# A change to a kernel

A Trainium2 kernel in raw Bass. Each change is traced through the code before it is run; then its result is given, and at the end why.

## The inputs

From the reference program:

~~~python
kernel_name = 'mk_gps_d1_gnn_r8_82fce6'
~~~

The reference program's inputs, by name, type and shape:

~~~text
x: float32 [6250, 256]
src: int32 [106250]
dst: int32 [106250]
edge_attr_16: float32 [106250, 16]
L0_gnn_W1: float32 [256, 256]
L0_gnn_att_src1: float32 [8, 32]
L0_gnn_att_dst1: float32 [8, 32]
L0_gnn_W_e1: float32 [16, 256]
L0_gnn_att_e1: float32 [8, 32]
L0_gnn_b1: float32 [256]
L0_gnn_W2: float32 [256, 256]
L0_gnn_att_src2: float32 [8, 32]
L0_gnn_att_dst2: float32 [8, 32]
L0_gnn_W_e2: float32 [16, 256]
L0_gnn_att_e2: float32 [8, 32]
L0_gnn_b2: float32 [256]
L0_mix_W_qkv: float32 [256, 768]
L0_mix_b_qkv: float32 [768]
L0_mix_W_out: float32 [256, 256]
L0_mix_b_out: float32 [256]
L0_ffn_router_w1: float32 [256, 128]
L0_ffn_router_b1: float32 [128]
L0_ffn_router_w2: float32 [128, 6]
L0_ffn_router_b2: float32 [6]
L0_ffn_expert_w1: float32 [6, 256, 256]
L0_ffn_expert_b1: float32 [6, 256]
L0_ffn_expert_w2: float32 [6, 256, 256]
L0_ffn_expert_b2: float32 [6, 256]
L0_ffn_expert_w3: float32 [6, 256, 256]
L0_ffn_expert_b3: float32 [6, 256]
~~~

## The kernel

This version passes the check below. Parts that the changes do not touch are left out, as marked.

~~~python
from contextlib import ExitStack
import numpy as np
import concourse.bass as bass
from concourse import mybir
F32 = mybir.dt.float32
BF16 = mybir.dt.bfloat16
I32 = mybir.dt.int32
U32 = mybir.dt.uint32
ALU = mybir.AluOpType
ACT = mybir.ActivationFunctionType
AX = mybir.AxisListType
P = 128
N = 6250
# ... lines 14 to 18 left out
NEXP = 6
NB = 50
NP = NB * P
GT = P // H
NG = -(-E // (P * GT))
# ... lines 24 to 28 left out
WIN = P + 1
BIG = 1e38
# ... lines 31 to 33 left out
CH = 2 * P
NCH = NP // CH
TH = (N - NEXP) // P + NEXP
TT = 2 * TH
NR = -(-N // P)
MW = 2 * F + 16
# ... lines 40 to 46 left out
def build(nc, x, src_t, dst_t, dst_g, first_row, last_row, edge_b, W1, as1, ad1, We1, ae1, b1, W2, as2, ad2, We2,
          ae2, b2, Wqkv, bqkv, Wout, bout, rw1, rb1, rw2, rb2, ew1, eb1, ew2, eb2, ew3, eb3, out):
    with ExitStack() as top:
# ... lines 50 to 56 left out
        conv = nc.dram_tensor("conv", (NP, F), F32).ap()
# ... lines 58 to 60 left out
        same = sb("same", [P, NG, P + 1], BF16)
# ... lines 62 to 70 left out
        row_iota = sb("row_iota", [P, P])
# ... lines 72 to 87 left out
        node = nc.dram_tensor("node", (NP, MW), F32).ap()
        mid = nc.dram_tensor("mid", (NP, MW), F32).ap()
# ... lines 90 to 93 left out
        who = sb("who", [P, TT], I32)
        owner = sb("owner", [1, TT + 6], I32)
# ... lines 96 to 98 left out
def prepare(nc, sb, pb, sem, v):
    ident, sep, same = v["ident"], v["sep"], v["same"]
    begins, ends_sep, ends_same, fix_rows = v["begins"], v["ends_sep"], v["ends_same"], v["fix_rows"]
    src_sb, rel, islast, first_sb = v["src_sb"], v["rel"], v["islast"], v["first_sb"]
    row_iota, hsel = v["row_iota"], v["hsel"]
    wext, wedge, gbias = v["wext"], v["wedge"], v["gbias"]
    wq, bq, vw, bvw, cst = v["wq"], v["bq"], v["vw"], v["bvw"], v["cst"]
    with ExitStack() as ctx:
        def tmp(name, shape, dt=F32):
            return sb(name, shape, dt, ctx)
# ... lines 109 to 149 left out
        load(first_b[:], v["first_row"].broadcast_to((P, T)))
        load(last_b[:], v["last_row"].broadcast_to((P, T)))
# ... lines 152 to 155 left out
        for k in range(GT):
            load(dg[H * k:H * k + H], v["dst_g"][:, k, :].unsqueeze(0).broadcast_to((H, NG, P)))
        for l in range(2):
            W, a_s, a_d, W_e, a_e = ((v[f"{n}{l + 1}"]) for n in ("W", "as", "ad", "We", "ae"))
            load(wext[:, :, l, 0:F], W.rearrange("(a p) f -> p a f", p=P))
            for j, a in enumerate((a_s, a_d, a_e)):
                load(att[:, 3 * l + j, :], a.rearrange("(a h) c -> a (h c)", a=1).broadcast_to((P, F)))
# ... lines 163 to 168 left out
        load(bq[:], bqkv[:, 0:F].broadcast_to((P, F)))
        load(wv[:], Wqkv[:, 2 * F:3 * F].rearrange("(a p) f -> p a f", p=P))
        load(wo[:], v["Wout"].rearrange("(a p) f -> p a f", p=P))
        load(bo[:], v["bout"].rearrange("(a f) -> a f", a=1).broadcast_to((P, F)))
# ... lines 173 to 183 left out
        def _(pool):
            nc.gpsimd.iota(pcol[:], pattern=[[0, 1]], base=0, channel_multiplier=1).then_inc(s_iota, 1)
            nc.gpsimd.iota(irow[:], pattern=[[1, P]], base=0, channel_multiplier=0).then_inc(s_iota, 1)
            nc.gpsimd.iota(ihead[:].rearrange("p a (h c) -> p a h c", c=C), pattern=[[4, 2], [1, 4], [0, C]],
# ... lines 188 to 193 left out
            nc.gpsimd.tensor_scalar(sep[:], same[:], BIG, -BIG, ALU.mult, ALU.add).then_inc(s_sep, 1)
        @block.vector
        def _(vec):
# ... lines 197 to 201 left out
            nc.vector.tensor_copy(row_iota[:], irow[:])
# ... lines 203 to 206 left out
            nc.vector.tensor_scalar(ident[:], row_iota[:], bitsf[:, 3:4], None, ALU.is_equal)
            nc.vector.tensor_scalar(bmask[:], row_iota[:, 0:H], bitsf[:, 2:3], None, ALU.is_equal)
# ... lines 209 to 213 left out
            nc.vector.memset(same[:, :, 0:1], 0.0)
            nc.vector.memset(same[:, :, P:P + 1], 0.0)
# ... lines 216 to 220 left out
            nc.vector.tensor_tensor(same[:, :, 1:P], dg[:, :, 1:P], dg[:, :, 0:P - 1], ALU.is_equal).then_inc(s_same, 1)
            vec.drain()
            nc.vector.tensor_single_scalar(ends_sep[:], begins[:], -BIG, ALU.mult)
            nc.vector.tensor_scalar(ends_same[:], begins[:], -1.0, 1.0, ALU.mult, ALU.add)
            for l in range(2):
                for j, to in ((0, wext[:, :, l, F:F + H]), (1, wext[:, :, l, F + H:ROW])):
                    nc.vector.tensor_tensor(prod[:], wext[:, :, l, 0:F],
                                            att[:, 3 * l + j, :].unsqueeze(1).broadcast_to((P, 2, F)), ALU.mult)
# ... lines 229 to 235 left out
                nc.vector.tensor_tensor(wedge[:, l], we_h[:, l, :].unsqueeze(1).broadcast_to((P, H, H)),
                                        bmask[:].unsqueeze(2).broadcast_to((P, H, H)), ALU.mult)
# ... lines 238 to 268 left out
def blocks(nc, sb, pb, sem, v):
# ... lines 270 to 272 left out
    with ExitStack() as ctx:
        def tmp(name, shape, dt=F32):
            return sb(name, shape, dt, ctx)
# ... lines 276 to 313 left out
        def run(eng, step):
# ... lines 315 to 322 left out
        def _(sp):
            sp.dma_start(wk[:], v["Wqkv"][:, F:2 * F].rearrange("(a p) f -> p a f", p=P)).then_inc(s["w_in"], 16)
            sp.dma_start(bk[:], v["bqkv"].rearrange("(a f) -> a f", a=1)[:, F:2 * F].broadcast_to((P, F))).then_inc(s["w_in"], 16)
# ... lines 326 to 328 left out
            def fetch(n, q):
                sp.wait_ge(s["xn"], n + 1)
                sp.dma_start(xb[:, q], x[bass.ds(n * CH, CH), :].rearrange("(b p) f -> p b f", p=P)).then_inc(s[f"x{q}"], 16)
            with sp.Fori(0, NCH // 2) as i:
                fetch(2 * i, 0)
                fetch(2 * i + 1, 1)
            fetch(NCH - 1, 0)
        @block.gpsimd
        def _(pool):
            nc.gpsimd.iota(inode[:], pattern=[[P, NB]], base=0, channel_multiplier=1).then_inc(s["mask"], 1)
            with pool.Fori(0, NCH) as n:
                pool.wait_ge(s["mv"], n + 1)
                nc.gpsimd.tensor_tensor(rstd[:], epsb[:], cst[:, 0:1].broadcast_to((P, 2)), ALU.pow).then_inc(s["rstd"], 1)
            pool.wait_ge(s["fin"], 1)
            nc.gpsimd.tensor_tensor(inv[:], norm[:], cst[:, 1:2].broadcast_to((P, 2)), ALU.pow).then_inc(s["finp"], 1)
        @block.vector
        def _(vec):
# ... lines 346 to 378 left out
            def centre(n):
                vec.wait_ge(s["k"], n + 1)
                nc.vector.tensor_tensor(kc[:], ps_k[:].rearrange("p (b f) -> p b f", b=2),
                                        bk[:].unsqueeze(1).broadcast_to((P, 2, F)), ALU.add).then_inc(s["kc"], 1)
            def keys(n, q):
# ... lines 384 to 386 left out
                nc.vector.reciprocal(inv[:], inv[:])
                vec.drain()
                nc.vector.tensor_tensor(inv[:], inv[:], nmask[:, bass.ds(2 * n, 2)], ALU.mult)
# ... lines 390 to 405 left out
            run(vec, step)
# ... lines 407 to 414 left out
            nc.vector.reciprocal(inv[:], inv[:])
# ... lines 416 to 428 left out
        def _(act):
# ... lines 430 to 443 left out
            def rows(n, q, h):
# ... lines 445 to 451 left out
                act.dma_start(table[bass.ds(n * CH, CH), :].rearrange("(b p) f -> p b f", p=P), row[:, q]
# ... lines 453 to 463 left out
            run(act, step)
# ... lines 465 to 467 left out
        def _(pe):
# ... lines 469 to 511 left out
            pe.sem_inc(s["row"], 1)
            pe.wait_ge(s["setup"], 1)
            turns(0, 0)
            run(pe, step)
            sums(NCH - 1, (NCH - 1) % 4, end=True)
            pe.wait_ge(s["fin"], 2)
            pe.wait_ge(s["rowc"], NCH)
            for b in range(2):
                for a in range(2):
                    nc.tensor.transpose(ps_end[:, b * F + a * P:b * F + a * P + P], kxs[:, a, b * P:b * P + P], ident[:])
            for a in range(2):
                nc.tensor.transpose(ps_k[0:1, a * P:a * P + P], kxs[:, a, F:F + 1], ident[:])
            for b in range(2):
                op = nc.tensor.matmul(ps_row[0][0:1, 0:F], bv2[:, b:b + 1], wvo[:, b, :], start=(b == 0), stop=(b == 1))
            op.then_inc(s["fins"], 1)
            pe.wait_ge(s["fin"], 3)
            for a in range(2):
                for b in range(2):
                    nc.tensor.matmul(turn[:, a * F:a * F + F], kxT[:, b, a * P:a * P + P], vw[:, b, :],
                                     start=(b == 0), stop=False)
                op = nc.tensor.matmul(turn[:, a * F:a * F + F], ksT[:, a * P:a * P + P], bvwk[:], start=False, stop=True)
            op.then_inc(s["fins"], 1)
def edges(nc, sb, pb, sem, v):
    layer = v["layer"]
    ident, acc, sep, same, ends = v["ident"], v["acc"], v["sep"], v["same"], v["ends"]
    parts, src_sb, rel, islast = v["parts"], v["src_sb"], v["rel"], v["islast"]
    first_sb, row_iota, wedge = v["first_sb"], v["row_iota"], v["wedge"]
    table = v["table"][layer]
    with ExitStack() as ctx:
        def tmp(name, shape, dt=F32):
            return sb(f"e{layer}_{name}", shape, dt, ctx)
        idx = tmp("idx", [P, 2, GT], I32)
        rows = [tmp(f"rows{q}", [P, GT, ROW]) for q in range(2)]
        win = tmp("win", [P, 2, GT, H])
        eattr = tmp("eattr", [P, 2, 2, P])
        hot = tmp("hot", [P, 2, GT, WIN])
        hotT = tmp("hotT", [P, 4, P])
        sepg = tmp("sepg", [P, P + 1], BF16)
        al = tmp("al", [P, P])
        lr = tmp("lr", [P, P])
# ... lines 552 to 565 stand in the diff
        s = {n: sem(f"e{layer}_{n}", ctx) for n in names}
        s_on = sem(f"e{layer}_on", ctx)
        ctx.callback(clear_semaphores, nc, [*s.values(), s_on])
        block = ctx.enter_context(nc.Block())
        def plain(eng):
            eng.wait_ge(s_on, 1)
        @block.sync
        def _(sp):
            first = [sp.alloc_register(f"e{layer}_sp{k}") for k in range(GT)]
            def fetch(g, q):
                sp.wait_ge(s["scores"], g + 1)
                plain(sp)
                sp.reg_load(first, first_sb[0:1, bass.ds(g * GT, GT)])
                for k in range(GT):
                    at = sp.snap(first[k], min_val=0, max_val=N)
                    sp.dma_start(win[:, q, k, :], table[bass.ds(at, P), F + H:ROW]).then_inc(s[f"win{q}"], 16)
                sp.dma_start(eattr[:, q], v["edge_b"][:, bass.ds(g * 2, 2), :]).then_inc(s[f"eattr{q}"], 16)
            with sp.Fori(0, NG // 2) as i:
                for q in range(2):
                    fetch(2 * i + q, q)
        @block.gpsimd
        def _(pool):
            pool.sem_inc(s_on, 1)
            def gather(g, q):
                pool.wait_ge(s["idx"], g + 1)
                for k in range(GT):
                    pool.wait_ge(s["msg"], 16 * g + k + 1)
                    pool.nop(nofuse=True)
                    nc.gpsimd.indirect_dma_start(
                        out=rows[q][:, k, :], out_offset=None, in_=table,
                        in_offset=bass.IndirectOffsetOnAxis(ap=idx[:, q, k:k + 1], axis=0)).then_inc(s[f"rows{q}"], 16)
            with pool.Fori(0, NG // 2) as i:
                for q in range(2):
# ... lines 599 to 611 stand in the diff
                if k == 0:
                    vec.wait_ge(s["probT"], g + 1)
                vec.wait_ge(s["sum"], 16 * g + 16 + k - 3)
                nc.vector.tensor_tensor(
                    msg[:, k % 4, :].rearrange("p (h c) -> p h c", c=C),
                    rows[q][:, k, 0:F].rearrange("p (h c) -> p h c", c=C),
                    ps_pr[q][:, H * k:H * k + H].unsqueeze(2).broadcast_to((P, H, C)), ALU.mult).then_inc(s["msg"], 1)
            def indices(g, q):
                nc.vector.tensor_copy(idx[:, q, :], src_sb[:, bass.ds(g * GT, GT)]).then_inc(s["idx"], 1)
            def leaky(g, q, i, more=True):
                vec.wait_ge(s[f"rows{q}"], 256 * i + 256)
                if more:
                    indices(g + 2, q)
                vec.wait_ge(s["scores"], g + 3)
                plain(vec)
                nc.vector.tensor_tensor(al[:].rearrange("p (k h) -> p k h", h=H),
                                        ps_al[:, 0:P].rearrange("p (k h) -> p k h", h=H), rows[q][:, :, F:F + H], ALU.add)
                vec.drain()
                nc.vector.scalar_tensor_tensor(lr[:], al[:], 0.2, al[:], ALU.mult, ALU.max).then_inc(s["leaky"], 1)
            def highest(g):
                nc.vector.tensor_copy(sepg[:], sep[:, bass.ds(g, 1), :].rearrange("p a b -> p (a b)"))
                vec.drain()
                vec.wait_ge(s["turned"], g + 1)
                nc.vector.tensor_tensor_scan(peak[:], sepg[:, 0:P], ps_al[:, P:2 * P], -BIG, ALU.add, ALU.max)
                vec.drain()
            def less_highest(g):
                nc.vector.tensor_tensor_scan(seg[:, ::-1], sepg[:, 1:P + 1][:, ::-1], peak[:, ::-1], -BIG, ALU.add, ALU.max)
# ... lines 639 to 670 stand in the diff
                        highest(n)
# ... lines 672 to 703 stand in the diff
            step(NG - 2, 0, NG // 2 - 1, ahead=False)
            step(NG - 1, 1, NG // 2 - 1, softmax=False, ahead=False)
        @block.scalar
        def _(act):
            first = [act.alloc_register(f"e{layer}_act{k}") for k in range(GT)]
# ... lines 709 to 717 stand in the diff
                plain(act)
                nc.scalar.activation(acc[:, :, bass.ds(at[k], P)], ps_sum[k % 4][:, :, 0:P], ACT.Copy).then_inc(s["window"], 1)
                nc.scalar.activation(parts[:, bass.ds(g * GT + k, 1)].rearrange("p t a b -> p (t a) b"),
                                     ps_sum[k % 4][:, :, 0:P + 1:P], ACT.Copy).then_inc(s["taken"], 1)
            def step(g, q, softmax=True, ahead=True):
                act.reg_load(first, first_sb[0:1, bass.ds(g * GT, GT)])
                at = [act.snap(first[k], min_val=0, max_val=N) for k in range(GT)]
                for k in range(GT):
                    window(g, k, at)
# ... lines 727 to 733 stand in the diff
            act.sem_inc(s["taken"], 4)
# ... lines 735 to 741 stand in the diff
                step(2 * i, 0)
                step(2 * i + 1, 1)
            step(NG - 2, 0, ahead=False)
            step(NG - 1, 1, softmax=False, ahead=False)
        @block.tensor
        def _(pe):
            def turn_hot(g, q, r):
                pe.wait_ge(s["hot"], 4 * g + r + 1)
                for k in range(4):
                    op = nc.tensor.transpose(ps_hot[:, k * P:k * P + P], hot[:, q, 4 * r + k, 0:P], ident[:])
                op.then_inc(s["hotT"], 1)
            def scores(g, q, r, i):
                if r == 0:
                    if not isinstance(g, int) or g > 0:
                        pe.wait_ge(s["less"], g)
                    pe.wait_ge(s[f"win{q}"], 256 * i + 256)
                    pe.wait_ge(s[f"eattr{q}"], 16 * i + 16)
                    for a in range(2):
                        nc.tensor.matmul(ps_al[:, 64 * a:64 * a + 64], eattr[:, q, a, :],
                                         wedge[:, layer].rearrange("p b h -> p (b h)"), start=(a == 0), stop=False,
                                         skip_group_check=True)
                pe.wait_ge(s["hotTc"], 4 * g + r + 1)
                for k in range(4):
                    m = H * (4 * r + k)
                    op = nc.tensor.matmul(ps_al[:, m:m + H], hotT[:, k, :], win[:, q, 4 * r + k, :], start=False,
                                          stop=(r == 3 and k == 3), skip_group_check=True)
                if r == 3:
                    op.then_inc(s["scores"], 1)
            def turn_alpha(g):
                pe.wait_ge(s["leaky"], g + 1)
                nc.tensor.transpose(ps_al[:, P:2 * P], lr[:], ident[:]).then_inc(s["turned"], 1)
            def turn_prob(g, q):
                pe.wait_ge(s["prob"], g + 1)
                nc.tensor.transpose(ps_pr[q][:, 0:P], prob[:], ident[:]).then_inc(s["probT"], 1)
            def total(g, q, k):
                pe.wait_ge(s["msg"], 16 * g + 32 + k + 1)
                pe.wait_ge(s["taken"], 16 * g + k + 1)
                for a in range(2):
                    op = nc.tensor.matmul(ps_sum[k % 4][:, a, 0:WIN], msg[:, k % 4, a * P:a * P + P], hot[:, q, k, :],
# ... lines 781 to 813 left out
def join(nc, sb, pb, sem, v):
    layer, acc, ends, parts = v["layer"], v["acc"], v["ends"], v["parts"]
    ident, hsel, wext, gbias, fix_rows = v["ident"], v["hsel"], v["wext"], v["gbias"], v["fix_rows"]
    begins, sep, same = v["begins"], v["ends_sep"], v["ends_same"]
# ... lines 818 to 821 left out
    with ExitStack() as ctx:
        def tmp(name, shape, dt=F32):
            return sb(f"j{layer}_{name}", shape, dt, ctx)
# ... lines 825 to 828 left out
        ex, weight = fwd, mx
# ... lines 830 to 837 left out
        ps = [pb(f"j{layer}_{q}", [P, 512], ctx) for q in range(4)]
        ps_row = [[pb(f"j{layer}_row{q}{k}", [P, 512], ctx) for k in range(2)] for q in range(2)]
        names = ("pick", "picked", "less", "ex", "weight", "inv", "spread", "taken", "total", "hT", "row", "rowc",
# ... lines 841 to 845 left out
        def _(sp):
            def store(n, q):
                sp.wait_ge(s["rowc"], n + 3)
                sp.dma_start(result[bass.ds(n * CH, CH), :].rearrange("(b p) f -> p b f", p=P), row[:, q]
# ... lines 850 to 855 left out
        def _(pool):
            pool.wait_ge(s["out0"], 16 * (HALF + 1))
            pool.wait_ge(s["out1"], 16 * HALF)
            for f in range(NFIX):
                n = min(P, T - f * P)
                pool.wait_ge(s["fixc"], f + 1)
                nc.gpsimd.indirect_dma_start(
                    out=result, out_offset=bass.IndirectOffsetOnAxis(ap=fix_rows[0:n, f:f + 1], axis=0),
# ... lines 864 to 866 left out
        def _(pe):
            def pick(what, f):
# ... lines 869 to 871 left out
                for k in range(4):
                    m = H * (4 * f + k)
                    op = nc.tensor.matmul(ps[f][0:H, 2 * NG * k:2 * NG * k + 2 * NG], ident[:, m:m + H], ends[:, :, :, what],
                                          start=True, stop=True, skip_group_check=True)
                op.then_inc(s["pick"], 1)
            def spread(of, half, f, bank):
                nc.tensor.matmul(ps[bank][:, 0:Q], hsel[0:H, half, :], of[:, f * Q:f * Q + Q], start=True, stop=True
# ... lines 879 to 931 left out
        def _(act):
            def entries(t):
                return t.rearrange("p (g f k e) -> p f k g e", g=NG, f=4, k=4)
            def picked(what, f):
                act.wait_ge(s["pick"], 4 * what + f + 1)
                nc.scalar.activation(entries((mx, sm)[what][:])[:, f],
                                     ps[f][0:H, 0:Q].rearrange("p (k g e) -> p k g e", k=4, e=2), ACT.Copy
                                     ).then_inc(s["picked"], 1)
            def biased(n, q):
                act.wait_ge(s["row"], n + 1)
                act.wait_ge(s["on"], 1)
                for h in range(2):
                    op = nc.scalar.activation(hT[:, q, h, :], acc[:, h, bass.ds(n * CH, CH)], FUNC,
# ... lines 945 to 965 left out
            act.wait_ge(s["less"], 1)
            nc.scalar.activation(ex[:], top[:], ACT.Exp).then_inc(s["ex"], 1)
# ... lines 968 to 980 left out
        def _(vec):
            vec.wait_ge(s["picked"], 4)
            nc.vector.tensor_tensor_scan(fwd[:], sep[0:H, 0:L], mx[:], -BIG, ALU.add, ALU.max)
            vec.drain()
            nc.vector.tensor_tensor_scan(top[:, ::-1], sep[0:H, 1:L + 1][:, ::-1], fwd[:, ::-1], -BIG, ALU.add, ALU.max)
            vec.drain()
            nc.vector.tensor_tensor(top[:], mx[:], top[:], ALU.subtract).then_inc(s["less"], 1)
            vec.wait_ge(s["picked"], 8)
            vec.wait_ge(s["ex"], 1)
            nc.vector.tensor_tensor(weight[:], ex[:], sm[:], ALU.mult)
# ... lines 991 to 993 left out
            nc.vector.tensor_tensor_scan(fwd[:], same[0:H, 0:L], weight[:], 0.0, ALU.mult, ALU.add)
            vec.drain()
            nc.vector.tensor_tensor_scan(top[:, ::-1], sep[0:H, 1:L + 1][:, ::-1], fwd[:, ::-1], -BIG, ALU.add, ALU.max)
# ... lines 997 to 999 left out
            nc.vector.reciprocal(inv[:], inv[:]).then_inc(s["inv"], 1)
            for half in range(2):
                for f in range(4):
                    vec.wait_ge(s["spread"], 4 * half + f + 1)
                    nc.vector.tensor_tensor(
                        a[:, f * Q:f * Q + Q].rearrange("p (t e) -> p t e", e=2),
                        ps[f][:, 0:Q].rearrange("p (t e) -> p t e", e=2),
                        parts[:, f * Q // 2:f * Q // 2 + Q // 2, half, :], ALU.mult).then_inc(s["taken"], 1)
                vec.drain()
                nc.vector.tensor_tensor_scan(b[:], same[:, 0:L], a[:], 0.0, ALU.mult, ALU.add)
# ... lines 1010 to 1012 left out
                nc.vector.tensor_tensor_scan(a[:, ::-1], same[:, 1:L + 1][:, ::-1], b[:, ::-1], 0.0, ALU.mult, ALU.add)
# ... lines 1014 to 1016 left out
            for half in range(2):
                for f in range(2):
                    vec.wait_ge(s["spread"], 8 + 2 * half + f + 1)
                    op = nc.vector.tensor_tensor(total[:, half, f * Q:f * Q + Q], total[:, half, f * Q:f * Q + Q],
                                                 ps[2 * half + f][:, 0:Q], ALU.mult)
# ... lines 1022 to 1032 left out
def front(nc, sb, pb, sem, v):
    ident, cst, wq, bq, vw, bvw, kvw = (v[k] for k in ("ident", "cst", "wq", "bq", "vw", "bvw", "kvw"))
    logits, x, conv, node = (v[k] for k in ("logits", "x", "conv", "node"))
    ew, eb, eb3 = v["ew"], v["eb"], v["eb3b"]
    with ExitStack() as ctx:
        def tmp(name, shape, dt=F32):
            return sb("f_" + name, shape, dt, ctx)
# ... lines 1040 to 1070 left out
        later += [(eb3[:], v["eb3"].rearrange("(a e) f -> a e f", a=1).broadcast_to((P, NEXP, F)))]
        small = [(rw1[:], v["rw1"].rearrange("(a p) f -> p a f", p=P)),
                 (rb1[:], v["rb1"].rearrange("(p b) -> p b", b=1)), (rw2[:], v["rw2"]),
                 (rb2[:], v["rb2"].rearrange("(a f) -> a f", a=1).broadcast_to((P, NEXP)))]
# ... lines 1075 to 1078 left out
        def _(sp):
            def step(n, i, k):
# ... lines 1081 to 1083 left out
                if there(n + 2):
                    q, at = (k + 2) % 2, (n + 2) * CH
                    sp.wait_ge(s["base"], n + 3)
                    sp.dma_start(xb[:, q], x[bass.ds(at, CH), :].rearrange("(b p) f -> p b f", p=P)).then_inc(s[f"x{q}"], 16)
                    sp.dma_start(cb[:, q], conv[bass.ds(at, CH), :].rearrange("(b p) f -> p b f", p=P)).then_inc(s[f"c{q}"], 16)
                if there(n - 1):
                    sp.wait_ge(s["x2"], n)
                    sp.dma_start(node[bass.ds((n - 1) * CH, CH), 0:F].rearrange("(b p) f -> p b f", p=P), x2[:, (k - 1) % 4]
                                 ).then_inc(s[f"x2{(k - 1) % 4}"], 16)
                    sp.wait_ge(s["yn"], n)
                    sp.dma_start(node[bass.ds((n - 1) * CH, CH), F:2 * F].rearrange("(b p) f -> p b f", p=P), yn[:, (k - 1) % 2]
# ... lines 1095 to 1103 left out
        def _(pool):
            def step(n, i, k):
                m, q, u = n + 2, (k + 2) % 2, (k + 2) % 4
                if there(m):
                    pool.wait_ge(s["eps"], m + 1)
                    nc.gpsimd.tensor_tensor(rstd[:, 0], eps[:, 0], cst[:, 0:1].broadcast_to((P, 2)), ALU.pow).then_inc(s["rstd"], 1)
                if there(n + 1):
                    pool.wait_ge(s["qss"], n + 2)
                    nc.gpsimd.tensor_tensor(qs[:, 4:6], qs[:, 2:4], cst[:, 1:2].broadcast_to((P, 2)), ALU.pow).then_inc(s["qsr"], 1)
                if there(m):
# ... lines 1114 to 1116 left out
                    elif m >= 4:
# ... lines 1118 to 1123 left out
                    nc.gpsimd.tensor_tensor(x2[:, u], x2[:, u], bvw[:].unsqueeze(1).broadcast_to((P, 2, F)), ALU.add
                                            ).then_inc(s["base"], 1)
                if there(n):
                    pool.wait_ge(s["eps2"], n + 1)
                    nc.gpsimd.tensor_tensor(rstd[:, 1], eps[:, 1], cst[:, 0:1].broadcast_to((P, 2)), ALU.pow).then_inc(s["rstd2"], 1)
            run_chunks(pool, step)
        @block.vector
        def _(vec):
# ... lines 1132 to 1144 left out
            def step(n, i, k):
# ... lines 1146 to 1151 left out
                if there(n + 1):
                    vec.wait_ge(s["q"], n + 2)
                    nc.vector.tensor_tensor(qc[:], ps_q[:].rearrange("p (b f) -> p b f", b=2),
                                            bq[:].unsqueeze(1).broadcast_to((P, 2, F)), ALU.add).then_inc(s["qc"], 1)
                if there(n - 2):
                    vec.wait_ge(s["lg"], n - 1)
                    nc.vector.tensor_tensor(logits[:, bass.ds(2 * n - 4, 2), :],
                                            ps_r[:, CH:CH + 2 * NEXP].rearrange("p (b e) -> p b e", b=2),
                                            rb2[:].unsqueeze(1).broadcast_to((P, 2, NEXP)), ALU.add).then_inc(s["lgc"], 1)
# ... lines 1161 to 1169 left out
                if there(n + 1):
# ... lines 1171 to 1173 left out
                    nc.vector.reciprocal(qs[:, 6:8], qs[:, 0:2])
# ... lines 1175 to 1180 left out
                    nc.vector.reciprocal(qs[:, 4:6], qs[:, 4:6])
# ... lines 1182 to 1198 left out
        def _(act):
            def turned(ps, to, wait, at, done):
                act.wait_ge(s[wait], at)
                nc.scalar.activation(to, ps[:].rearrange("p (a m) -> p a m", a=2), ACT.Copy).then_inc(s[done], 1)
# ... lines 1203 to 1228 left out
        def _(pe):
            def turn(of, ps, done):
                for a in range(2):
                    for b in range(2):
                        op = nc.tensor.transpose(ps[:, a * CH + b * P:a * CH + b * P + P], of[:, b, a * P:a * P + P], ident[:])
# ... lines 1234 to 1287 left out
def dispatch(nc, sb, pb, sem, v):
    row_iota, logits, node = v["row_iota"], v["logits"], v["node"]
    who, owner = v["who"], v["owner"]
    RING = 3
    NQ = -(-NR // 4)
    with ExitStack() as ctx:
        def tmp(name, shape, dt=F32):
            return sb("d_" + name, shape, dt, ctx)
        prob = tmp("prob", [P, NB, NEXP])
# ... lines 1297 to 1321 left out
        it = tmp("it", [1, 2, TH], I32)
        itf = tmp("itf", [1, 2, TH])
        past = tmp("past", [1, 2, TH, NEXP - 1])
        ownf = tmp("ownf", [1, 2, TH])
        spared = v["acc"][:].rearrange("p a n -> p (a n)")
        lane = spared[:, 0:RING * 8 * P].rearrange("p (q c l) -> p q c l", q=RING, l=P)
        tile, scaled = (spared[:, at:at + RING * 4 * TT].rearrange("p (q b j t) -> p q b j t", q=RING, b=4, j=2)
                        for at in (4096, 8192))
        empty = tmp("empty", [P, 2, TH])
# ... lines 1331 to 1333 left out
        s_iota, s_less, s_ex, s_gap, s_e, s_sel, s_ps, s_hot, s_scaled, s_used, s_who, s_weight, s_stored = (
            sem("d_" + n, ctx) for n in ("iota", "less", "ex", "gap", "e", "sel", "ps", "hot", "scaled", "used", "who",
# ... lines 1336 to 1340 left out
        def _(sp):
            sp.wait_ge(s_weight, 1)
            sp.dma_start(node.rearrange("(b p) f -> p b f", p=P)[:, :, 2 * F:MW], weight[:]).then_inc(s_stored, 16)
            sp.wait_ge(s_stored, 16)
        @block.gpsimd
        def _(pool):
            nc.gpsimd.iota(pcol[:], pattern=[[0, 1]], base=0, channel_multiplier=1).then_inc(s_iota, 1)
            nc.gpsimd.iota(nodei[:], pattern=[[P, NB]], base=1, channel_multiplier=1).then_inc(s_iota, 1)
            nc.gpsimd.iota(it[:], pattern=[[TH, 2], [1, TH]], base=0, channel_multiplier=0).then_inc(s_iota, 1)
        @block.scalar
        def _(act):
            act.wait_ge(s_less, 1)
            nc.scalar.activation(prob[:], logits[:], ACT.Exp).then_inc(s_ex, 1)
            act.wait_ge(s_gap, 1)
            nc.scalar.activation(a2[:], a1[:], ACT.Exp).then_inc(s_e, 1)
# ... lines 1356 to 1364 left out
        def _(pe):
# ... lines 1366 to 1372 left out
            for c in range(NQ):
                pe.wait_ge(s_scaled, c + 1)
                for b in range(of_chunk(c)):
                    for j in range(2):
                        op = nc.tensor.matmul(ps_who[j][:, 0:TH], lane[:, c % RING, 2 * b + j, :], scaled[:, c % RING, b, j, :],
# ... lines 1378 to 1380 left out
        def _(vec):
            def wide(col):
                return col.unsqueeze(2).broadcast_to((P, NB, NEXP))
            def choose(of, j):
# ... lines 1385 to 1388 left out
                nc.vector.tensor_tensor(cand[:], cand[:], desc[:].unsqueeze(1).broadcast_to((P, NB, NEXP)), ALU.mult)
# ... lines 1390 to 1404 left out
            nc.vector.tensor_scalar(desc[:], row_iota[:, 0:NEXP], -1.0, float(NEXP), ALU.mult, ALU.add)
            vec.drain()
            nc.vector.memset(goes[:, :, 0:1], 0.0)
            nc.vector.tensor_scalar(below[:], row_iota[:], pcolf[:, 0:1], None, ALU.is_gt)
# ... lines 1409 to 1413 left out
            nc.vector.tensor_reduce(a1[:], prob[:], AX.X, ALU.add)
            vec.drain()
            nc.vector.reciprocal(a1[:], a1[:])
            vec.drain()
            nc.vector.tensor_tensor(prob[:], prob[:], wide(a1[:]), ALU.mult)
            vec.drain()
            choose(prob, 0)
            nc.vector.scalar_tensor_tensor(rest[:], sel[:, 0], -2.0, prob[:], ALU.mult, ALU.add)
# ... lines 1422 to 1430 left out
            nc.vector.reciprocal(weight[:, :, 0], a1[:])
# ... lines 1432 to 1446 left out
            for j in range(2):
                nc.vector.tensor_tensor_scan(ends[:, j], ones[:, 0:NEXP], tilesf[:, j], float(j * TH), ALU.mult, ALU.add)
# ... lines 1449 to 1460 left out
            for j in range(2):
                nc.vector.tensor_tensor(pos[:, j], pos[:, j], tilesf[:, j].unsqueeze(2).broadcast_to((P, NEXP, NB)), ALU.add)
# ... lines 1463 to 1468 left out
            vec.drain()
            nc.vector.tensor_copy(place[:], placef[:])
            vec.drain()
            by_block = place[:].rearrange("p j b -> p b j")
            nc.vector.tensor_single_scalar(half[:, 0], by_block, P - 1, ALU.bitwise_and)
            nc.vector.tensor_single_scalar(half[:, 1], by_block, 7, ALU.logical_shift_right)
            vec.drain()
            nc.vector.tensor_copy(halff[:], half[:])
            vec.drain()
            for c in range(NQ):
                n, q, at = of_chunk(c), c % RING, 4 * c
                if c >= RING:
                    vec.wait_ge(s_used, c - RING + 1)
                nc.vector.tensor_tensor(
                    tile[:, q, 0:n],
                    row_iota[:, 0:TT].rearrange("p (j t) -> p j t", j=2).unsqueeze(1).broadcast_to((P, n, 2, TH)),
                    halff[:, 1, at:at + n, :].unsqueeze(3).broadcast_to((P, n, 2, TH)), ALU.is_equal)
                nc.vector.tensor_tensor(
                    lane[:, q, 0:2 * n, :], row_iota[:].unsqueeze(1).broadcast_to((P, 2 * n, P)),
                    halff[:, 0, at:at + n, :].rearrange("p b j -> p (b j)").unsqueeze(2).broadcast_to((P, 2 * n, P)),
                    ALU.is_equal).then_inc(s_hot, 1)
            for j in range(2):
                nc.vector.tensor_tensor(past[:, j], itf[:, j].unsqueeze(2).broadcast_to((1, TH, NEXP - 1)),
                                        ends[0:1, j, 0:NEXP - 1].unsqueeze(1).broadcast_to((1, TH, NEXP - 1)), ALU.is_ge)
            vec.drain()
            nc.vector.tensor_reduce(ownf[:], past[:], AX.X, ALU.add)
            nc.vector.memset(owner[:, TT:TT + 6], 0)
            vec.drain()
            nc.vector.tensor_copy(owner[:, 0:TT], ownf[:].rearrange("p j t -> p (j t)"))
            vec.wait_ge(s_who, 1)
            for j in range(2):
                nc.vector.tensor_scalar(empty[:, j], ps_who[j][:, 0:TH], 0.0, pcolf[:, 1:2], ALU.is_equal, ALU.mult)
            vec.drain()
            for j in range(2):
                nc.vector.scalar_tensor_tensor(empty[:, j], ps_who[j][:, 0:TH], -1.0, empty[:, j], ALU.add, ALU.add)
            vec.drain()
            nc.vector.tensor_copy(who[:], empty[:].rearrange("p j t -> p (j t)"))
def experts(nc, sb, pb, sem, v):
    ident, node, mid, out = v["ident"], v["node"], v["mid"], v["out"]
# ... lines 1508 to 1514 stand in the diff
        y = tmp("y", [P, RY, MW])
        z = tmp("z", [P, AHEAD, MW])
        w = tmp("w", [P, 2, 2, 2, F])
        yT = tmp("yT", [P, 2, 2, P])
        h1 = tmp("h1", [P, 2, P])
        h2 = tmp("h2", [P, 2, P])
        raw = tmp("raw", [P, F])
        ps_y = [pb(f"x_y{q}", [P, 512], ctx) for q in range(2)]
        ps_1 = [pb(f"x_1{q}", [P, 512], ctx) for q in range(2)]
        ps_2 = [pb(f"x_2{q}", [P, 512], ctx) for q in range(2)]
        ps_3 = [pb(f"x_3{q}", [P, 512], ctx) for q in range(2)]
        names = ("y0", "y1", "y2", "y3", "y4", "y5", "put0", "put1", "put2", "put3", "put4", "put5", "z", "pad",
                 "yt", "ytc", "h1", "h1c", "h2", "h2c", "o", "oc", "w", "on")
        s = {n: sem("x_" + n, ctx) for n in names}
        block = ctx.enter_context(nc.Block())
        @block.sync
        def _(sp):
            sp.wait_ge(s["on"], 1)
            for to, width in ((mid, MW), (out, F)):
                sp.dma_start(to[NP - P:NP, :], z[:, 0, 0:width]).then_inc(s["pad"], 16)
                sp.dma_start(to[N:NP - P, :], z[0:NP - P - N, 0, 0:width]).then_inc(s["pad"], 16)
        @block.gpsimd
        def _(pool):
            nc.gpsimd.memset(z[:, 0, :], 0.0).then_inc(s["on"], 1)
            def fetch(t, of):
                u, turn = t % RY, t // RY
                if turn > 0:
                    pool.wait_ge(s[f"put{u}"], 16 * turn)
                nc.gpsimd.indirect_dma_start(
                    out=y[:, u, :], out_offset=None, in_=of,
                    in_offset=bass.IndirectOffsetOnAxis(ap=who[:, t:t + 1], axis=0)).then_inc(s[f"y{u}"], 16)
            def fetch_sums(t):
                nc.gpsimd.indirect_dma_start(
                    out=z[:, t - TH, :], out_offset=None, in_=mid,
                    in_offset=bass.IndirectOffsetOnAxis(ap=who[:, t:t + 1], axis=0)).then_inc(s["z"], 16)
            def store(t):
                pool.wait_ge(s["oc"], t + 3)
                u = t % RY
                if t == 0:
                    pool.wait_ge(s["pad"], 16 * 4)
                else:
                    pool.wait_ge(s[f"put{(t - 1) % RY}"], 16 * ((t - 1) // RY + 1))
                if t < TH:
                    nc.gpsimd.indirect_dma_start(
                        out=mid, out_offset=bass.IndirectOffsetOnAxis(ap=who[:, t:t + 1], axis=0),
                        in_=y[:, u, :], in_offset=None).then_inc(s[f"put{u}"], 16)
                else:
                    nc.gpsimd.indirect_dma_start(
                        out=out, out_offset=bass.IndirectOffsetOnAxis(ap=who[:, t:t + 1], axis=0),
                        in_=y[:, u, 0:F], in_offset=None).then_inc(s[f"put{u}"], 16)
            for t in range(AHEAD):
                fetch(t, node)
            for t in range(TT):
                if t + AHEAD < TH + AHEAD:
                    fetch(t + AHEAD, node)
                elif t == TH:
                    for u in range(RY):
                        pool.wait_ge(s[f"put{u}"], 16 * (TH // RY))
                    for k in range(AHEAD):
                        fetch_sums(TH + k)
                        if k < AHEAD - 1:
                            fetch(TH + AHEAD + k, mid)
                    fetch(TH + 2 * AHEAD - 1, mid)
                elif t >= TH + AHEAD and t + AHEAD < TT:
                    fetch(t + AHEAD, mid)
                store(t)
            for u in range(RY):
                pool.wait_ge(s[f"put{u}"], 16 * (TT // RY))
        @block.scalar
        def _(act):
            regs = [act.alloc_register(f"x_act{k}") for k in range(RY)]
            act.sem_inc(s["ytc"], 2)
            act.sem_inc(s["h1c"], 2)
            with act.Fori(0, TT // RY) as i:
                act.reg_load(regs, owner[0:1, bass.ds(RY * i, RY)])
                for k in range(RY):
                    t, q = RY * i + k, k % 2
                    e = act.snap(regs[k], min_val=0, max_val=NEXP - 1)
                    act.wait_ge(s["yt"], t + 1)
                    act.wait_ge(s["h1"], t + 1)
                    nc.scalar.activation(yT[:, q], ps_y[q][:, 0:F].rearrange("p (a m) -> p a m", a=2), ACT.Copy
                                         ).then_inc(s["ytc"], 1)
                    act.wait_ge(s["h1"], t + 3)
                    act.wait_ge(s["h2"], t + 2)
                    act.wait_ge(s["on"], 1)
                    for a in range(2):
                        op = nc.scalar.activation(h1[:, a, :], ps_1[q][:, a * P:a * P + P], ACT.Relu,
                                                  bias=eb[:, 0, bass.ds(e, 1), a:a + 1].rearrange("p e a -> p (e a)"))
                    op.then_inc(s["h1c"], 1)
        @block.vector
        def _(vec):
            regs = [vec.alloc_register(f"x_vec{k}") for k in range(RY + 2)]
            def weights(k, e):
                nc.vector.tensor_copy(w[:, k % 2].rearrange("p m a f -> p m (a f)"),
                                      ew[:, 0:2, bass.ds(e, 1)].rearrange("p m e a f -> p m (e a f)")).then_inc(s["w"], 1)
            def six(i, j, first=False, later=False):
                vec.reg_load(regs, owner[0:1, bass.ds(RY * i, RY + 2)])
                own = [vec.snap(regs[k], min_val=0, max_val=NEXP - 1) for k in range(RY + 2)]
                if first:
                    vec.wait_ge(s["on"], 1)
                    weights(0, own[0])
                    weights(1, own[1])
                for k in range(RY):
                    t, q = RY * i + k, k % 2
                    e = own[k]
                    vec.wait_ge(s["h2"], t + 3)
                    vec.wait_ge(s["o"], t + 1)
                    vec.wait_ge(s["on"], 1)
                    for a in range(2):
                        op = nc.vector.tensor_scalar(h2[:, a, :], ps_2[q][:, a * P:a * P + P],
                                                     eb[:, 1, bass.ds(e, 1), a:a + 1].rearrange("p e a -> p (e a)"), 0.0,
# ... lines 1626 to 1630 left out
                    nc.vector.tensor_tensor(raw[:], ps_3[q][:, 0:F], eb3[:, bass.ds(e, 1), :].rearrange("p e f -> p (e f)"), ALU.add)
                    vec.drain()
                    so_far = y[:, k, 0:F]
                    if later and k < AHEAD:
                        vec.wait_ge(s["z"], 16 * AHEAD)
# ... lines 1636 to 1641 left out
            with vec.Fori(1, TH // RY) as i:
                six(i, 0)
            six(TH // RY, 1, later=True)
            with vec.Fori(TH // RY + 1, TT // RY) as i:
                six(i, 1)
        @block.tensor
        def _(pe):
# ... lines 1649 to 1655 left out
            def products(k, m, ps, of, done):
                for a in range(2):
                    for h in range(2):
                        op = nc.tensor.matmul(ps[k % 2][:, a * P:a * P + P], w[:, k % 2, m, h, a * P:a * P + P],
# ... lines 1660 to 1670 left out
            def third(t, k, e):
# ... lines 1672 to 1674 left out
                for h in range(2):
                    op = nc.tensor.matmul(ps_3[k % 2][:, 0:F], h2[:, h, :],
                                          ew[:, 2, bass.ds(e, 1), h, :].rearrange("p e f -> p (e f)"), start=(h == 0), stop=(h == 1))
                op.then_inc(s["o"], 1)
            def six(i, begin=False, end=False):
                pe.reg_load(regs, owner[0:1, bass.ds(RY * i, RY)])
# ... lines 1681 to 1697 left out
            with pe.Fori(1, TT // RY - 1) as i:
                six(i)
            six(TT // RY - 1, end=True)
# ... lines 1701 to 1736 left out
~~~

## The check

Each version is built for the chip and then run in the instruction-level simulator with its race detector on. The run must end, and the outputs must be finite and agree with the reference within bounds. A version can fail by a data race, a semaphore race, a deadlock, NaN or inf, wrong values, a read of memory that it has not written, or a refusal by the build. The simulator fills memory that was never written with NaN and refuses most reads of bytes that still belong to an earlier tile.

## Change 1, to the kernel above

~~~diff
--- before.py
+++ after.py
@@ -552,14 +552,13 @@
         peak = tmp("peak", [P, P])
         seg = tmp("seg", [P, P])
         less = tmp("less", [P, P])
-        ex = tmp("ex", [P, P])
-        run = tmp("run", [P, P])
         tot = tmp("tot", [P, P])
         prob = tmp("prob", [P, P])
         msg = tmp("msg", [P, 4, F])
         ps_al = pb(f"e{layer}_ps_al", [P, 512], ctx)
         ps_pr = [pb(f"e{layer}_ps_pr{q}", [P, 512], ctx) for q in range(2)]
         ps_hot = pb(f"e{layer}_ps_hot", [P, 512], ctx)
+        ex, run, iota = ([ps[:, P * c:P * c + P] for ps in ps_pr] for c in (1, 2, 3))
         ps_sum = [pb(f"e{layer}_ps_sum{q}", [P, 2, F], ctx) for q in range(4)]
         names = ("idx", "rows0", "rows1", "win0", "win1", "eattr0", "eattr1", "hot", "hotT", "hotTc",
                  "scores", "leaky", "turned", "less", "ex", "prob", "probT", "msg", "sum", "window", "taken")
@@ -599,13 +598,13 @@
                     gather(2 * i + q, q)
         @block.vector
         def _(vec):
-            def one_hots(g, q, r):
+            def one_hots(g, q, r, at):
                 if not isinstance(g, int) or g > 1:
                     vec.wait_ge(s["sum"], 16 * g + 4 * r - 12)
                 plain(vec)
                 nc.vector.tensor_copy(hot[:, q, 4 * r:4 * r + 4, P:P + 1],
                                       islast[:, bass.ds(g * GT + 4 * r, 4)].unsqueeze(2))
-                nc.vector.tensor_tensor(hot[:, q, 4 * r:4 * r + 4, 0:P], row_iota[:].unsqueeze(1).broadcast_to((P, 4, P)),
+                nc.vector.tensor_tensor(hot[:, q, 4 * r:4 * r + 4, 0:P], iota[at].unsqueeze(1).broadcast_to((P, 4, P)),
                                         rel[:, bass.ds(g * GT + 4 * r, 4)].unsqueeze(2).broadcast_to((P, 4, P)),
                                         ALU.is_equal).then_inc(s["hot"], 1)
             def message(g, q, k):
@@ -639,32 +638,32 @@
                 vec.drain()
                 nc.vector.tensor_tensor(less[:], ps_al[:, P:2 * P], seg[:], ALU.subtract).then_inc(s["less"], 1)
                 nc.vector.tensor_copy(ends[:, bass.ds(g, 1), :, 0:1].rearrange("p a b c -> p (a b c)"), seg[:, 0:P:P - 1])
-            def running(g):
+            def running(g, q):
                 vec.wait_ge(s["ex"], g + 2)
-                nc.vector.tensor_tensor_scan(run[:], same[:, bass.ds(g, 1), 0:P].rearrange("p a b -> p (a b)"), ex[:],
+                nc.vector.tensor_tensor_scan(run[q], same[:, bass.ds(g, 1), 0:P].rearrange("p a b -> p (a b)"), ex[q],
                                              0.0, ALU.mult, ALU.add)
                 vec.drain()
-            def whole(g):
-                nc.vector.tensor_tensor_scan(tot[:, ::-1], sepg[:, 1:P + 1][:, ::-1], run[:, ::-1], -BIG, ALU.add, ALU.max)
+            def whole(g, q):
+                nc.vector.tensor_tensor_scan(tot[:, ::-1], sepg[:, 1:P + 1][:, ::-1], run[q][:, ::-1], -BIG, ALU.add, ALU.max)
                 vec.drain()
                 nc.vector.tensor_copy(ends[:, bass.ds(g, 1), :, 1:2].rearrange("p a b c -> p (a b c)"), tot[:, 0:P:P - 1])
-                nc.vector.tensor_single_scalar(run[:], tot[:], 1e-16, ALU.add)
-                vec.drain()
-            def inverse():
-                nc.vector.reciprocal(seg[:], run[:])
-                vec.drain()
-            def probability(g):
+                nc.vector.tensor_single_scalar(run[q], tot[:], 1e-16, ALU.add)
+                vec.drain()
+            def inverse(q):
+                nc.vector.reciprocal(seg[:], run[q])
+                vec.drain()
+            def probability(g, q):
                 if not isinstance(g, int) or g > 0:
                     vec.wait_ge(s["probT"], g)
-                nc.vector.tensor_tensor(prob[:], ex[:], seg[:], ALU.mult).then_inc(s["prob"], 1)
+                nc.vector.tensor_tensor(prob[:], ex[q], seg[:], ALU.mult).then_inc(s["prob"], 1)
             def step(g, q, i, softmax=True, ahead=True):
                 n, p = g + 1, 1 - q
                 for k in range(GT):
                     message(g, q, k)
                     if softmax and k == 1:
-                        one_hots(n, p, 3)
+                        one_hots(n, p, 3, q)
                     if ahead and k == 5:
-                        one_hots(g + 2, q, 0)
+                        one_hots(g + 2, q, 0, q)
                     if softmax and k == 6:
                         leaky(n, p, i if p == 1 else i + 1, more=ahead)
                     if softmax and k == 7:
@@ -672,32 +671,35 @@
                     if softmax and k == 8:
                         less_highest(n)
                     if ahead and k == 9:
-                        one_hots(g + 2, q, 1)
+                        one_hots(g + 2, q, 1, q)
                     if softmax and k == 10:
-                        running(n)
+                        running(n, p)
                     if softmax and k == 11:
-                        whole(n)
+                        whole(n, p)
                     if softmax and k == 12:
-                        inverse()
+                        inverse(p)
                     if softmax and k == 13:
-                        probability(n)
+                        probability(n, p)
                     if ahead and k == 14:
-                        one_hots(g + 2, q, 2)
+                        one_hots(g + 2, q, 2, q)
             vec.sem_inc(s["msg"], 32)
             vec.wait_ge(s_on, 1)
+            for q in range(2):
+                nc.vector.tensor_copy(iota[q], row_iota[:])
+            vec.drain()
             indices(0, 0)
             indices(1, 1)
             for r in range(4):
-                one_hots(0, 0, r)
+                one_hots(0, 0, r, 0)
             for r in range(3):
-                one_hots(1, 1, r)
+                one_hots(1, 1, r, 1)
             leaky(0, 0, 0)
             highest(0)
             less_highest(0)
-            running(0)
-            whole(0)
-            inverse()
-            probability(0)
+            running(0, 0)
+            whole(0, 0)
+            inverse(0)
+            probability(0, 0)
             with vec.Fori(0, NG // 2 - 1) as i:
                 step(2 * i, 0, i)
                 step(2 * i + 1, 1, i)
@@ -709,9 +711,9 @@
             def hot_copy(g, r):
                 act.wait_ge(s["hotT"], 4 * g + r + 1)
                 nc.scalar.activation(hotT[:], ps_hot[:].rearrange("p (k e) -> p k e", k=4), ACT.Copy).then_inc(s["hotTc"], 1)
-            def exps(g):
+            def exps(g, q):
                 act.wait_ge(s["less"], g + 1)
-                nc.scalar.activation(ex[:], less[:], ACT.Exp).then_inc(s["ex"], 1)
+                nc.scalar.activation(ex[q], less[:], ACT.Exp).then_inc(s["ex"], 1)
             def window(g, k, at):
                 act.wait_ge(s["window"], 16 * g + k + 1)
                 act.wait_ge(s["sum"], 16 * g + 16 + k + 1)
@@ -727,7 +729,7 @@
                     if softmax and k == 1:
                         hot_copy(g + 1, 3)
                     if softmax and k == 8:
-                        exps(g + 1)
+                        exps(g + 1, 1 - q)
                     if ahead and k in (5, 9, 14):
                         hot_copy(g + 2, {5: 0, 9: 1, 14: 2}[k])
             act.sem_inc(s["window"], 1)
@@ -735,7 +737,7 @@
             act.sem_inc(s["ex"], 1)
             for r in range(4):
                 hot_copy(0, r)
-            exps(0)
+            exps(0, 0)
             for r in range(3):
                 hot_copy(1, r)
             with act.Fori(0, NG // 2 - 1) as i:
@@ -1508,7 +1510,7 @@
     who, owner = v["who"], v["owner"]
     ew, eb, eb3 = v["ew"], v["eb"], v["eb3b"]
     RY = 6
-    AHEAD = 3
+    AHEAD = 4
     with ExitStack() as ctx:
         def tmp(name, shape, dt=F32):
             return sb("x_" + name, shape, dt, ctx)
~~~

### Trace

1. The diff in order.
 - Hunk 1 (edges): SBUF `ex` and `run` [P,P] go. `ex`, `run` and `iota` become lists of slices at columns 128, 256 and 384 of the two PSUM banks `ps_pr[q]`.
 - Hunk 2: `one_hots` takes `at` and reads `iota[at]` instead of `row_iota`.
 - Hunk 3: `running`, `whole`, `inverse` and `probability` take `q`. In `step`, the softmax uses `p = 1 - q` and the one-hots use `q`.
 - Hunk 4: the same calls change in the loop, the prologue writes `iota[0]` and `iota[1]` and drains, and the prologue calls get bank numbers.
 - Hunks 5 to 7: `exps` writes `ex[q]`, with bank `1 - q` in the loop and bank 0 first.
 - Hunk 8 (experts): `AHEAD` goes from 3 to 4. This changes the shape of `z` and the order of fetches on the gpsimd queue.

2. Space. Each `ps_pr[q]` is [P,512] fp32, exactly one 2 KiB bank. Columns 0:128 hold the transposed probabilities, and the three new slices end at 512, so nothing overlaps. Banks: `ps_al` 1, `ps_pr` 2, `ps_hot` 1, `ps_sum` 4, total 8 as before. In SBUF, edges loses 1 KiB and experts gains one row of MW = 528 floats, 2112 bytes. The experts total cannot be formed from the printed lines.

3. Operand rules. May the Vector engine take these PSUM operands? The Trainium skill's PSUM page allows at most one PSUM tensor input per VectorE instruction, and 4-byte writes.
 - `running`: `same` from SBUF, `ex[q]` from PSUM.
 - `whole`: `sepg` from SBUF, `run[q]` from PSUM.
 - `inverse`: only `run[q]`.
 - `probability`: `ex[q]` from PSUM, `seg` from SBUF.
 - `one_hots`: `iota[at]` from PSUM, `rel` from SBUF.
 One PSUM input each, all new outputs fp32. No gpsimd instruction touches these names.

4. First writes. `iota[q]` is written by `tensor_copy(iota[q], row_iota[:])` after `wait_ge(s_on, 1)`, then `vec.drain()`, then read by `one_hots(0, 0, r, 0)`. `ex[0]` is written by `exps(0, 0)` and read after `wait_ge(s["ex"], 2)`: one from `act.sem_inc(s["ex"], 1)`, one from the activation. `run[0]` is written by the scan before `whole`. A transpose into columns 0:128 may clear written-bits in the bank but leaves the data of the other columns, and no matmul accumulates in it.

5. Bank conflicts, ACT against DVE. Step g=0, q=0: DVE does `message(0,0,k)` in bank 0 and one-hots with `at=0`, bank 0. At k=8 `less_highest(1)` releases `less`, and ACT writes `ex[1]` in bank 1. DVE then does message 9 and `one_hots(2,0,1,0)` in bank 0, and touches bank 1 only in `running(1,1)`, after the wait for `ex` >= 3. Step g=1, q=1 mirrors this: ACT writes `ex[0]` after `less` of group 2, while messages and one-hots are in bank 1. DVE's last use of bank 0, `message(0,0,15)`, precedes that `less` increment with drains between. In the prologue, DVE after `less(0)` only copies `ends` and waits. The middle and last trips keep the parity, since NG - 2 is passed as q=0 and NG - 1 as q=1. No overlap there.

6. Bank conflicts, PE against the others. `turn_prob(n, p)` waits `prob` >= n+1, signalled by the instruction that reads `ex[p]`. After it DVE runs message 14, `one_hots(g+2,q,2,q)` and message 15, all in bank q. The next touch of bank p is `message(n,p,0)`, behind `wait_ge(s["probT"], g + 1)` with its own g. ACT's next write to bank p is two groups later, behind `less`, which follows those messages. Ordered by `probT` and `less`.

7. Experts constants: TH = 6244 // 128 + 6 = 48 + 6 = 54, TT = 108, RY = 6, TH // RY = 9. `y` has 6 slots. The first loop fetches 0..3. For t < 54, each trip calls `fetch(t + 4, node)` and then `store(t)`.

8. Can the steady fetch run at AHEAD = 4? At t=2, `fetch(6)` uses slot 0, turn 1, and waits `put0` >= 16, raised by store(0), issued at t=0. In general fetch(t+4) needs store(t-2), issued two trips before. At t=53, fetch(57) uses slot 3, turn 9, and needs store(51), also issued. This part makes progress. On the vector side `k < AHEAD` takes k=0..3 and waits `z` >= 64, matching four `fetch_sums`.

9. The turn at t = 54. The first test, `t + AHEAD < TH + AHEAD`, is 58 < 58, false; `elif t == TH` is taken. `wait_ge(put{u}, 144)` for all six slots is met by stores 0..53, nine per slot. Then for k in 0..3 comes `fetch_sums(54 + k)`, and for k < 3 `fetch(58 + k, mid)`.
 - fetch(58): slot 4, turn 9, waits `put4` >= 144. Met.
 - fetch(59): slot 5, turn 9, waits `put5` >= 144. Met.
 - fetch(60): slot 0, turn 60 // 6 = 10, waits `put0` >= 160.

10. Who raises `put0` to 160? The printed increments of `put{u}` are in `store(t)` with u = t % 6. Slot 0 gets stores 0, 6, ..., 48, nine of them, 144. The tenth is store(54), which stands after this whole branch, at `store(t)` in the same trip t = 54, on the same gpsimd queue. That queue is blocked in `pool.wait_ge(s["put0"], 160)`, so store(54) is never issued. Nothing printed on another engine increments `put0`.

11. Was this safe with AHEAD = 3? There the branch fetched 57, 58 and then TH + 5 = 59: slots 3, 4, 5, turn 9, threshold 144, all met. With 4, the branch reaches up to 61, beyond 59, the last tile whose slot is free before store(54). So the constant alone creates the cycle. It does not depend on timing or routing, since these are Python constants.

12. Weighing. The edges rewrite holds on the printed lines; its riskiest access is ACT's write of `ex[1 - q]`, closed by bank parity and `less`. The experts change stops the gpsimd queue at fetch(60) on every schedule; the later stores to `out` never happen and the block never ends. An SBUF overflow from 2112 bytes is only possible, not shown. The forecast is a deadlock on `put0` at t = 54.

Verdict before the run: it deadlocks (chance of passing: 3 in 100).

### Result

The version deadlocked.

~~~text
DeadlockException: Deadlock detected!
simulate(): machine quiescent with 6 timeline(s) still parked — deadlock:
  Core 0: PL waits for an instruction of its own.
  The program has branches, so an instruction said to be still to come may never run.
  Core 0: PL is stuck at I-11106 (RegisterMove, just before kernel.py:1545): x_put0 (Sem126) is 144 and must be >= 160. PL I-11119 (DMACopy, kernel.py:1564) would add 16, but comes 8 instructions after this wait, on the same engine; 8 more instructions would add to it.
  Core 0: ACT is stuck at I-11676 (EventSemaphore, just before kernel.py:1603): x_h1 (Sem116) is 59 and must be >= 60. PE I-13079 (Matmult, kernel.py:1661) adds 1 on each pass of its loop, and PE is stuck in that loop at I-13120; 10 more instructions would add to it.
  Core 0: PE is stuck at I-13120 (EventSemaphore, just before kernel.py:1678): x_h2c (Sem113) is 57 and must be >= 58. DVE I-12334 (TensorScalarPtr, kernel.py:1626) would add 1, but comes 5 instructions after I-12321, where DVE is stuck; 10 more instructions would add to it.
  Core 0: SP is stuck at I-13523 (EventSemaphore, just after kernel.py:1537): barrier_Pool_Activation_PE_DVE_SP_release (Sem97) is 0 and must be >= 1. PL I-13526 (EventSemaphore) would add 4, but comes 266 instructions after I-11106, where PL is stuck.
  Core 0: DVE is stuck at I-12321 (TensorScalarPtr, kernel.py:1639): x_z (Sem120) is 48 and must be >= 64. PL I-11110 (DMACopy, kernel.py:1549) would add 16, but comes 3 instructions after I-11106, where PL is stuck.
~~~

## Trying a fix

Steps 9 to 11 found it: PL stops in fetch(60) with x_put0 at 144 against 160, while store(54) stands later on the same queue. A repair must end the turn's fetches ahead of store(54) at tile 59 or earlier and resume at t = 56, so AHEAD = 4 stays.

~~~diff
--- before.py
+++ after.py
@@ -1575,8 +1575,7 @@
                     for k in range(AHEAD):
                         fetch_sums(TH + k)
-                        if k < AHEAD - 1:
+                        if k < RY - AHEAD:
                             fetch(TH + AHEAD + k, mid)
-                    fetch(TH + 2 * AHEAD - 1, mid)
-                elif t >= TH + AHEAD and t + AHEAD < TT:
+                elif t + AHEAD >= TH + RY and t + AHEAD < TT:
                     fetch(t + AHEAD, mid)
                 store(t)
~~~

The turn now fetches 58 and 59, t = 55 fetches nothing, and t = 56 starts with fetch(60), after store(54). Tiles 60 to 107 follow once each, always two stores behind their slot's reuse. All four sums are still issued, so x_z reaches 64. The risk left is a wrong value in the PSUM rewrite or in the unprinted use of z, which the deadlock could have hidden; the build and the edge phase ran already. Chance of passing: 88 in 100.

The patched version passed the check.

The run confirms that the gpsimd queue gets past the turn and that all outputs, with the PSUM slices of the edge phase, agree with the reference within bounds; the patched version was not run on a chip. The patch cures the fault and adds no wait. It keeps `AHEAD = 4` and gives up only the burst fetch of tiles 60 and 61, which now come at t = 56 and 57. The try's "must" is too strict about t = 56: `fetch(60)` at t = 55 would also stand after `store(54)`. The trip t = 56 is where the steady `fetch(t + AHEAD, mid)` reaches tile 60.

## Why change 1 failed

An in-order instruction stream cannot pass a wait for a count that can be reached only with increments that follow the wait on the same stream. The message reports this case: PL waits for an instruction of its own. Before the change `RY` was exactly twice `AHEAD`, so the branch's last tile, `TH + 2 * AHEAD - 1`, was also `TH + RY - 1`, the last one whose slot the first phase's stores had freed. A chip would hang as well (not run).

The trace in hindsight. Steps 9 and 10 decided it, and step 11's comparison holds too: branch tiles end at 59 with 3 and at 61 with 4. The result settles step 2's open doubt, since the version built and ran, so the extra 2112 bytes of `z` fit. The patched version changes only the gpsimd loop, so the `ex`, `run` and `iota` slices of steps 3 to 6 also passed the check, which proves nothing about a chip. Step 10's claim about other engines rested on printed lines only; the message names the next increment on PL itself.

To carry over. When a prefetch distance or the number of slots in its ring changes, recount every special-case branch that issues several fetches before the trip's own store: each fetch's slot, turn and threshold against the increments that come from stores already issued on that queue or from another engine that can still go on.
